# A change to a kernel

A Trainium2 kernel in raw Bass. Each change is traced through the code before it is run; then its result is given, and at the end why.

## The inputs

The reference program's inputs, by name, type and shape:

~~~text
x: float32 [10000, 512]
src: int32 [20000]
dst: int32 [20000]
L0_gnn_Wl0: float32 [512, 512]
L0_gnn_bl0: float32 [512]
L0_gnn_Wr0: float32 [512, 512]
L0_gnn_a0: float32 [512]
L0_gnn_Wl1: float32 [512, 512]
L0_gnn_bl1: float32 [512]
L0_gnn_Wr1: float32 [512, 512]
L0_gnn_a1: float32 [512]
L0_gnn_Wl2: float32 [512, 512]
L0_gnn_bl2: float32 [512]
L0_gnn_Wr2: float32 [512, 512]
L0_gnn_a2: float32 [512]
L0_ffn_Wr: float32 [512, 8]
L0_ffn_br: float32 [8]
L0_ffn_W1: float32 [8, 512, 64]
L0_ffn_b1: float32 [8, 64]
L0_ffn_W2: float32 [8, 64, 512]
L0_ffn_b2: float32 [8, 512]
~~~

## The kernel

This version passes the check below. Parts that the changes do not touch are left out, as marked.

~~~python
from contextlib import ExitStack
import concourse.bass as bass
from concourse import mybir
ALU = mybir.AluOpType
ACT = mybir.ActivationFunctionType
AX = mybir.AxisListType
F32 = mybir.dt.float32
F32R = mybir.dt.float32r
BF16 = mybir.dt.bfloat16
I32 = mybir.dt.int32
U32 = mybir.dt.uint32
P = 128
EPS = 1e-5
FAR = 1 << 22
def at(i, c, ring):
    return i * ring + c, c % ring, i + c // ring
def build(nc, x, src, dst, Wl, bl, Wr, al, Wg, bg, W1, b1, W2, b2, out):
    N, D = x.shape
    E = src.shape[0]
    X = W1.shape[0]
    F = W1.shape[2]
    C = D // P
    LAYERS = len(Wl)
# ... lines 24 to 27 left out
    PAIRS = NT // 2
# ... lines 29 to 32 left out
    def uses(slot):
        return PAIRS + (slot == 0)
    y_d = nc.dram_tensor("y_rows", (NT * P, D), F32, kind="Internal").ap()
    s_d = nc.dram_tensor("sum_rows", (ET * P + 1, D), F32, kind="Internal").ap()
    with ExitStack() as ctx:
        def sb(name, shape, dt=F32):
            return ctx.enter_context(nc.sbuf_tensor(name, shape, dt))
        def pb(name, shape, dt=F32):
            return ctx.enter_context(nc.psum_tensor(name, shape, dt))
        def sem(name):
            return ctx.enter_context(nc.semaphore(name))
        def sems(name, n):
            return [sem(f"{name}{k}") for k in range(n)]
        res = sb("res", [P, NT, D])
        wy_at = nc.sbuf_base
        wy = sb("wy", [P, C, D])
        wz = sb("wz", [P, C, D])
        rows = sb("rows", [P, 4, D])
        outs = sb("outs", [P, 4, D])
        xTs = sb("xTs", [P, 2, C, P])
        hTs_at = nc.sbuf_base
# ... lines 54 to 83 stand in the diff
        onehot = hTs1.bitcast(BF16).rearrange("p (g n) -> p g n", g=4)
        mendM = hTs1[:, 0:2 * ET].rearrange("p (b t) -> p b t", b=2)
        openlo = [hTs1[:, 320:320 + P], outs[:, 3, 320:320 + P]]
        loT = outs[:, 3, 0:ET]
        hiT = outs[:, 3, ET:2 * ET]
        counts, colsum, starts, work = (outs[:, 2, 80 * k:80 * k + NT] for k in range(4))
        dstT = outs[:, 2, 320:320 + ET]
        def tmp(k, n=P):
# ... lines 92 to 98 stand in the diff
            return tmp(flts[name][b])
        psT = [pb(f"psT{s}", [P, D]) for s in range(2)]
        psY = [pb(f"psY{s}", [P, D]) for s in range(2)]
        psS = [pb(f"psS{s}", [P, D]) for s in range(2)]
        psH = pb("psH", [P, D])
        psM = pb("psM", [P, D])
        ids_pad = sem("ids_pad")
# ... lines 106 to 111 stand in the diff
        lists_ps = sem("lists_ps")
        lists_set = sem("lists_set")
        plan_in = sem("plan_in")
        plan_ps = sem("plan_ps")
        plan_rp = sem("plan_rp")
        plan_hf = sem("plan_hf")
        plan_done = sem("plan_done")
        wy_in = sem("wy_in")
        wz_in = sem("wz_in")
        bvec_in = sem("bvec_in")
        avec_in = sem("avec_in")
        x_in = sems("x_in", 2)
        xe_in = sems("xe_in", 2)
        ix_n = sems("ix_n", 2)
        node_in = sems("node_in", 2)
        vchain = sem("vchain")
        xn_ready = sems("xn_ready", 2)
        xT_ps = sems("xT_ps", 2)
        xT_sb = sems("xT_sb", 2)
        xT_kept = sems("xT_kept", 2)
        y_ps = sems("y_ps", 2)
        y_sb = sems("y_sb", 2)
# ... lines 134 to 139 stand in the diff
        edge_in = sems("edge_in", 4)
        hi_set = sems("hi_set", 4)
        lo_set = sems("lo_set", 4)
        sel_set = sems("sel_set", 4)
        seg_ps = sems("seg_ps", 4)
        seg_sb = sems("seg_sb", 4)
        seg_st = sems("seg_st", 4)
        xT_back = sems("xT_back", 2)
        z_ps = sems("z_ps", 2)
        z_sb = sems("z_sb", 2)
        mend_in = sem("mend_in")
        mend_g = sem("mend_g")
        mend_ps = sem("mend_ps")
        mend_add = sem("mend_add")
        mend_st = sem("mend_st")
        lg_ps = sems("lg_ps", 2)
        lg_sb = sems("lg_sb", 2)
        p_sb = sems("p_sb", 2)
        cw_set = sems("cw_set", 2)
        hg_sb = sems("hg_sb", 2)
        cw_ps = sems("cw_ps", 2)
        cw_sb = sems("cw_sb", 2)
        hT_ps = sems("hT_ps", 2)
        hT_sb = sems("hT_sb", 2)
        o_ps = sems("o_ps", 2)
        o_sb = sems("o_sb", 2)
        o_st = sems("o_st", 2)
        block = ctx.enter_context(nc.Block())
        def all_turns(eng, signals, rounds, step=1):
            for slot, s in enumerate(signals):
                eng.wait_ge(s, rounds * uses(slot) * step)
# ... lines 171 to 175 left out
        def each_pair(eng, step, fresh):
            for i in turns(eng, PAIRS, fresh):
                for c in range(2):
                    step(i, c)
            step(PAIRS, 0)
        def each_four(eng, step, fresh):
            for i in turns(eng, PAIRS, fresh):
                for c in range(4):
                    step(i, c)
            step(PAIRS, 0)
        def rows_of(t, n=P):
            return slice(t * P, t * P + n) if isinstance(t, int) else bass.ds(t * P, n)
        def kept(t, n=P):
# ... lines 189 to 197 stand in the diff
        def _(sp):
            def load_w(buf, w, signal):
                sp.dma_start(buf[:, :, :], w.rearrange("(c p) n -> p c n", p=P)).then_inc(signal, 16)
            def load_row(buf, v, signal):
                sp.dma_start(buf[:, :], v.partition_broadcast(P)).then_inc(signal, 16)
            def store_y(i, c, k):
                t, s, n = at(i, c, 2)
                sp.wait_ge(y_sb[s], k * uses(s) + n + 1)
                sp.dma_start(y_d[rows_of(t)], outs[:, s, :]).then_inc(y_st[s], 16)
            sp.wait_ge(ids_pad, 2)
            for name, v in (("src", src), ("dst", dst)):
                sp.dma_start(int_rows(name, 0), v[0:P * P].rearrange("(t p) -> t p", p=P)).then_inc(ids_in, 16)
                sp.dma_start(int_rows(name, 1)[0:EB - 1], v[P * P:E - ER].rearrange("(t p) -> t p", p=P))\
                  .then_inc(ids_in, 16)
# ... lines 212 to 217 stand in the diff
            load_row(bvec, bl[0], bvec_in)
# ... lines 219 to 225 stand in the diff
                sp.wait_ge(seg_sb[g], l * uses(g) + n + 1)
                sp.dma_start(s_d[rows_of(t)], outs[:, g, :]).then_inc(seg_st[g], 16)
            for l in range(LAYERS):
                if l > 0:
                    all_turns(sp, xn_ready, l + 1)
                    load_row(avec, al[l], avec_in)
                each_four(sp, lambda i, c: store_seg(i, c, l), l == 0)
                for g in range(4):
                    sp.wait_ge(seg_ps[g], (l + 1) * uses(g))
                if l + 1 < LAYERS:
                    load_w(wy, Wl[l + 1], wy_in)
                else:
                    for e in range(X):
                        sp.dma_start(wy[:, :, e * F:(e + 1) * F], W1[e].rearrange("(c p) f -> p c f", p=P))\
                          .then_inc(wy_in, 16)
                for g in range(4):
                    sp.wait_ge(seg_st[g], 16 * (l + 1) * uses(g))
                starts_d = s_d[0:ET * P].rearrange("(t p) d -> t p d", p=P)[:, 0, :]
                for b, r in BLOCKS:
                    sp.dma_start(rows[0:r, b, :], starts_d[b * P:b * P + r]).then_inc(mend_in, 16)
                all_turns(sp, z_sb, l + 1)
                if l + 1 < LAYERS:
                    load_w(wz, Wr[l + 1], wz_in)
                    load_row(bvec, bl[l + 1], bvec_in)
                    each_pair(sp, lambda i, c: store_y(i, c, l + 1), False)
                else:
                    load_w(wz, W2.rearrange("e f d -> (e f) d"), wz_in)
                    load_row(bvec, b1.rearrange("e f -> (e f)"), bvec_in)
            def store_out(i, c, r=P):
                t, s, n = at(i, c, 2)
# ... lines 256 to 267 stand in the diff
            all_turns(sp, o_st, 1, 16)
            sp.wait_ge(zero_st, 16)
        @block.gpsimd
        def _(pool):
            pool.memset(int_rows("src", 1), 0).then_inc(ids_pad, 1)
            pool.memset(int_rows("dst", 1), -1).then_inc(ids_pad, 1)
            pool.iota(iota[:, :], pattern=[[1, P]], base=0, channel_multiplier=0,
                      allow_small_or_imprecise_dtypes=True).then_inc(const_set, 1)
            pool.memset(ident[:, :], 0.0).then_inc(const_set, 1)
            pool.memset(hTs0[:, 0:2 * P], 1.0).then_inc(const_set, 1)
            pool.memset(hTs0[:, 2 * P:3 * P], 0.0).then_inc(const_set, 1)
            pool.memset(zeros[0:1, :], 0.0).then_inc(zero_set, 1)
            pool.wait_ge(const_set, 4)
            pool.affine_select(out=ident[:, :], in_=ident[:, :], compare_op=ALU.not_equal, fill=1.0, base=0,
                               pattern=[[-1, P]], channel_multiplier=1).then_inc(const_set, 1)
            pool.affine_select(out=lower, in_=lower, compare_op=ALU.is_gt, fill=0.0, base=0,
                               pattern=[[1, P]], channel_multiplier=-1).then_inc(const_set, 1)
            pool.memset(first[0:1, :], 1.0).then_inc(const_set, 1)
# ... lines 286 to 305 stand in the diff
                t, g, n = at(i, c, 4)
                used = l * uses(g) + n
                pool.wait_ge(lo_set[g], used)
                pool.tensor_copy(ixe[:, g:g + 1], col(srcT, t)).then_inc(ix_e[g], 1)
                pool.wait_ge(ix_e[g], used + 1)
# ... lines 311 to 320 stand in the diff
                                        in_offset=bass.IndirectOffsetOnAxis(ap=ixn[:, s:s + 1], axis=0),
                                        bounds_check=i + (ZERO + c)).then_inc(node_in[s], 16)
            for l in range(LAYERS):
                if l == 0:
                    pool.wait_ge(lists_set, 1)
# ... lines 326 to 332 left out
                for b, r in BLOCKS:
                    pool.indirect_dma_start(out=rows[0:r, 2 + b, :], out_offset=None, in_=s_d,
                                            in_offset=bass.IndirectOffsetOnAxis(ap=ixf[0:r, b:b + 1], axis=0),
# ... lines 336 to 338 left out
                for b, r in BLOCKS:
                    pool.wait_ge(mend_add, 2 * l + b + 1)
                    pool.indirect_dma_start(out=s_d, out_offset=bass.IndirectOffsetOnAxis(
                                                ap=ixf[0:r, 2 + b:3 + b], axis=0),
                                            in_=rows[0:r, 2 + b, :], in_offset=None,
                                            bounds_check=ZERO, oob_is_err=False).then_inc(mend_st, 16)
                pool.wait_ge(mend_st, 32 * (l + 1))
                if l + 1 < LAYERS:
# ... lines 347 to 360 stand in the diff
                for c in range(C):
                    mm = pe.transpose(dest[:, c * P:(c + 1) * P], tile[:, c * P:(c + 1) * P], ident[:, :])
                if signal is not None:
                    mm.then_inc(signal, 1)
            def product(dest, xT, w, signal=None, last=True):
                for c in range(C):
# ... lines 367 to 373 stand in the diff
                    mm = pe.transpose(psS[b][:, k * P:k * P + r], flt_rows(name, b)[0:r, :], ident[0:r, 0:r])
                mm.then_inc(lists_ps, 1)
            def x_transpose(i, c, k):
                t, s, n = at(i, c, 2)
                pe.wait_ge(xn_ready[s], k * uses(s) + n + 1)
                pe.wait_ge(xT_kept[s], k * uses(s) + n)
                transposes(psT[s], rows[:, 2 + s, :], xT_ps[s])
            def y_product(i, c, k):
# ... lines 382 to 384 left out
                product(psY[s][:, :], xTs[:, s], wy, y_ps[s])
# ... lines 386 to 422 left out
            def segment_sum(i, c, l):
                t, g, n = at(i, c, 4)
                used = l * uses(g) + n
                before = (g + 2) % 4
                pe.wait_ge(seg_sb[before], l * uses(before) + n + (g >= 2))
                pe.wait_ge(sel_set[g], used + 1)
                pe.wait_ge(hi_set[g], used + 1)
                pe.wait_ge(lo_set[g], used + 1)
# ... lines 431 to 433 left out
            for l in range(LAYERS):
# ... lines 435 to 449 left out
                for b, r in BLOCKS:
                    for kb, kr in BLOCKS:
                        mm = pe.matmul(psS[b][0:r, :], mendM[0:kr, kb, b * P:b * P + r], rows[0:kr, kb, :],
                                       start=(kb == 0), stop=(kb == 1))
                    mm.then_inc(mend_ps, 1)
            def x_turn(i, c):
                t, s, n = at(i, c, 2)
# ... lines 457 to 506 stand in the diff
        def _(act):
            def copy(o, i_, signal):
                act.activation(o, i_, ACT.Copy).then_inc(signal, 1)
            def keep_xT(i, c, k):
                t, s, n = at(i, c, 2)
                act.wait_ge(xT_ps[s], k * uses(s) + n + 1)
                act.wait_ge(y_ps[s], k * uses(s) + n)
                copy(xTs[:, s].rearrange("p c n -> p (c n)"), psT[s][:, :], xT_sb[s])
                copy(kept(t), psT[s][:, :], xT_kept[s])
            def take_y(i, c, k):
                t, s, n = at(i, c, 2)
                act.wait_ge(y_ps[s], k * uses(s) + n + 1)
# ... lines 519 to 524 left out
            def high(i, c, l):
# ... lines 526 to 535 left out
            for l in range(LAYERS):
# ... lines 537 to 559 left out
                high(PAIRS - 1, 2, l)
                take_sums(PAIRS - 1, 1, l)
                high(PAIRS - 1, 3, l)
                give_xT(PAIRS, 0, l)
                take_sums(PAIRS - 1, 2, l)
                high(PAIRS, 0, l)
                take_sums(PAIRS - 1, 3, l)
                take_sums(PAIRS, 0, l)
            def take_xT(i, c):
                t, s, n = at(i, c, 2)
                act.wait_ge(xT_ps[s], LAYERS * uses(s) + n + 1)
                act.wait_ge(y_ps[s], LAYERS * uses(s) + n)
                copy(xTs[:, s].rearrange("p c n -> p (c n)"), psT[s][:, :], xT_sb[s])
# ... lines 573 to 602 stand in the diff
            done = [0]
            def link(ins):
                done[0] += 1
                ins.then_inc(vchain, 1)
                dve.wait_ge(vchain, done[0])
            def linker(tile, per):
                k = [0]
                base = done[0]
                def one(ins):
                    k[0] += 1
                    ins.then_inc(vchain, 1)
                    dve.wait_ge(vchain, tile * per + (base + k[0]))
                    assert k[0] <= per
                return one
# ... lines 617 to 623 stand in the diff
                dve.tensor_scalar(int_rows("hi", b)[0:r], int_rows("dst", b)[0:r], 7, None,
                                  ALU.arith_shift_right).then_inc(vchain, 1)
                dve.tensor_copy(flt_rows("dst", b)[0:r], int_rows("dst", b)[0:r]).then_inc(vchain, 1)
                dve.tensor_copy(flt_rows("src", b)[0:r], int_rows("src", b)[0:r]).then_inc(vchain, 1)
            done[0] += 8
            dve.wait_ge(vchain, done[0])
            for b, r in BLOCKS:
                val, dstf = flt_rows("val", b), flt_rows("dst", b)
                dve.tensor_copy(flt_rows("lo", b)[0:r], int_rows("lo", b)[0:r]).then_inc(vchain, 1)
                dve.tensor_copy(flt_rows("hi", b)[0:r], int_rows("hi", b)[0:r]).then_inc(vchain, 1)
                dve.memset(val[0:r, 0:1], 0.0).then_inc(vchain, 1)
                dve.tensor_copy(op[0:r, b, DST:DST + 1], dstf[0:r, 0:1]).then_inc(vchain, 1)
                dve.tensor_tensor(val[0:r, 1:P], dstf[0:r, 1:P], dstf[0:r, 0:P - 1], ALU.not_equal)\
                   .then_inc(vchain, 1)
            done[0] += 10
            dve.wait_ge(vchain, done[0])
            for b, r in BLOCKS:
                val = flt_rows("val", b)
                dve.tensor_copy(op[0:r, b, LO:LO + 1], flt_rows("lo", b)[0:r, 0:1]).then_inc(vchain, 1)
                dve.tensor_copy(op[0:r, b, HI:HI + 1], flt_rows("hi", b)[0:r, 0:1]).then_inc(vchain, 1)
                dve.tensor_tensor(val[0:r, 1:P], val[0:r, 1:P], iota[0:r, 1:P], ALU.mult).then_inc(vchain, 1)
            done[0] += 6
            dve.wait_ge(vchain, done[0])
            for b, r in BLOCKS:
                val = flt_rows("val", b)
                link(dve.tensor_tensor_scan(flt_rows("head", b)[0:r], val[0:r], val[0:r], 0.0,
                                            ALU.max, ALU.max))
            dve.sem_inc(rows_set, 1)
            dve.wait_ge(lists_ps, 2)
            for b, r in BLOCKS:
                for k, table in enumerate((srcT[:, :], loT, hiT, headT[:, :])):
                    dve.tensor_copy(table[:, b * P:b * P + r], psS[b][:, k * P:k * P + r]).then_inc(vchain, 1)
# ... lines 656 to 674 stand in the diff
                moments(s, rows[:, s, :], linker(t, 2))
# ... lines 676 to 682 stand in the diff
                dve.tensor_scalar(onehot[:, g, 0:P], iota[:, :], col(loT, t), None, ALU.is_equal)\
                   .then_inc(oh_set[g], 1)
                dve.tensor_scalar(onehot[:, g, P:P + NT], iota[:, 0:NT], col(hiT, t), None, ALU.is_equal)\
                   .then_inc(oh_set[g], 1)
            norm_x(0, 0)
# ... lines 688 to 696 left out
            def make_plan():
# ... lines 698 to 719 left out
                for b, r in BLOCKS:
# ... lines 721 to 731 left out
                    link(dve.tensor_scalar(mendM[0:r, b, :], psM[0:r, 2 * P:2 * P + ET], o(DST), o(BEGUN),
                                           ALU.is_equal, ALU.mult))
                dve.sem_inc(plan_done, 1)
            def take_z(i, c, l):
                t, s, n = at(i, c, 2)
                dve.wait_ge(z_ps[s], l * uses(s) + n + 1)
                dve.tensor_tensor(kept(t), psY[s][:, :], bvec[:, :], ALU.add).then_inc(z_sb[s], 1)
            def select(i, c, l):
                t, g, n = at(i, c, 4)
                dve.wait_ge(seg_ps[g], l * uses(g) + n)
                dve.tensor_scalar(sel[:, g, :], iota[:, :], col(headT, t), None, ALU.is_equal)\
                   .then_inc(sel_set[g], 1)
            def low(i, c, l):
                t, g, n = at(i, c, 4)
# ... lines 746 to 762 stand in the diff
                dve.wait_ge(bvec_in, 16 * (l + 1))
                for e in range(2):
                    select(0, e, l)
                    low(0, e, l)
                for i in turns(dve, PAIRS - 1, l == 0):
                    for c in range(2):
                        take_z(i, c, l)
                        for e in (2 * c + 2, 2 * c + 3):
                            select(i, e, l)
                            low(i, e, l)
                take_z(PAIRS - 1, 0, l)
                for e in (2, 3):
                    select(PAIRS - 1, e, l)
                    low(PAIRS - 1, e, l)
                take_z(PAIRS - 1, 1, l)
                select(PAIRS, 0, l)
                low(PAIRS, 0, l)
                take_z(PAIRS, 0, l)
                dve.wait_ge(mend_g, 32 * (l + 1))
                for b, r in BLOCKS:
                    dve.wait_ge(mend_ps, 2 * l + b + 1)
                    dve.tensor_tensor(rows[0:r, 2 + b, :], rows[0:r, 2 + b, :], psS[b][0:r, :], ALU.add)\
                       .then_inc(mend_add, 1)
                dve.wait_ge(avec_in, 16 * (l + 1))
                all_turns(dve, z_sb, l + 1)
# ... lines 788 to 866 stand in the diff
def kernel(**inputs):
    import numpy as _np
    import concourse.bacc as _bacc
    from concourse import mybir as _mybir
    from concourse.bass_utils import run_bass_kernel_spmd as _run
# ... lines 872 to 883 left out
~~~

## The check

Each version is built for the chip and then run in the instruction-level simulator with its race detector on. The run must end, and the outputs must be finite and agree with the reference within bounds. A version can fail by a data race, a semaphore race, a deadlock, NaN or inf, wrong values, a read of memory that it has not written, or a refusal by the build. The simulator fills memory that was never written with NaN and refuses most reads of bytes that still belong to an earlier tile. The race detector takes semaphore waits and drains, with what follows from them, as order. Queue order serves between TensorE's matmuls and transposes, except in the row-tile case below; on another engine it does not order a compute instruction's write after an earlier compute instruction's read, whatever the distance. It also counts as data races, when nothing orders them, two engines on one PSUM bank and 32-partition quadrant, reads included; two matmuls from different row tiles of one tiling mode into one bank and quadrant; and two Pool instructions in which different Q7 cores both read or both write the same 16 partitions, the cores being counted from each operand's start partition. A wait on an engine's compute instruction covers its earlier compute instructions. Most reads of SBUF or PSUM bytes last written under another tensor's name are refused, padding included.

## Change 1, to the kernel above

~~~diff
--- before.py
+++ after.py
@@ -54,30 +54,29 @@
         hTs = sb("hTs", [P, 2, C, P])
         bvec = sb("bvec", [P, D])
         avec = sb("avec", [P, D])
-        b2s = sb("b2s", [X, D])
+        b2s = sb("b2s", [4 * X, D], F32R)
         ident = sb("ident", [P, P])
         iota = sb("iota", [P, P])
+        lists_at = nc.sbuf_base
         lists = sb("lists", [P, 2 * ET])
         nodeI = sb("nodeI", [P, NT], I32)
         rdeg = sb("rdeg", [P, NT])
-        ixe = sb("ixe", [P, 4], I32)
-        ixn = sb("ixn", [P, 2], I32)
-        ixf = sb("ixf", [P, 4], I32)
+        small = sb("small", [P, 12])
+        ixe, ixn, ixf = (small[:, k:k + n].bitcast(I32) for k, n in ((0, 4), (4, 2), (6, 4)))
+        half, scrap = small[:, 10:11], small[0:1, 11:12]
         wgs = sb("wgs", [P, C, X])
         bgs = sb("bgs", [P, X])
-        half = sb("half", [P, 1])
-        scrap = sb("scrap", [1, 1])
-        st = sb("st", [P, 2, 12])
-        sm = sb("sm", [P, 2, 4 * X])
-        LG, PR, TOP, CW = (X * k for k in range(4))
-        smi = sb("smi", [P, 8], U32)
+        st = sb("st", [P, 2, 17])
+        sm = sb("sm", [P, 2, 8 * X])
+        LG, EX, TOP, CW, HIGH, LOW = (X * k for k in (0, 1, 2, 3, 4, 6))
+        STAT, MEAN, VAR, RSTD, SHIFT, LOWEST, SUM, INV, IDX, TOPW = 0, 6, 7, 8, 9, 10, 11, 12, 13, 15
         op = sb("op", [P, 2, 8])
         LO, HI, DST, START, HEAD, BEGUN, NEXT, PREV = range(8)
         hTs0 = hTs[:, 0].rearrange("p c n -> p (c n)")
         hTs1 = hTs[:, 1].rearrange("p c n -> p (c n)")
         srcT = lists[:, 0:ET].bitcast(I32)
         headT = lists[:, ET:2 * ET]
-        cwT = lists[0:X, 0:2 * P].rearrange("e (s p) -> e s p", s=2)
+        cwT = nc.alloc_sbuf_tensor_at("cwT", [4 * X, 2, P], F32R, offset=lists_at)
         parts = nc.alloc_sbuf_tensor_at("parts", [P, 2, 2, D], F32R, offset=wy_at)
         sel = nc.alloc_sbuf_tensor_at("sel", [P, 4, P], F32R, offset=hTs_at)
         lower, ones, first = (hTs[:, 0, k, :] for k in range(3))
@@ -92,7 +91,12 @@
             return res[:, NT - 8 + k // 4, (k % 4) * P:(k % 4) * P + n]
         ints = {"src": (0, 1), "dst": (2, 3), "lo": (4, 5), "hi": (6, 7)}
         flts = {"src": (8, 9), "lo": (10, 11), "hi": (12, 13), "head": (14, 15), "dst": (16, 17), "val": (18, 19)}
+        smi = lists[:, 2 * P:2 * P + 8].bitcast(U32)
         zeros = tmp(24, D)
+        b2raw = tmp(20, D)[0:4 * X]
+        b2high = tmp(28, D)[0:4 * X]
+        group = outs[0:4 * X, 0, 0:1].bitcast(I32)
+        is_low, is_high = outs[0:4 * X, 0, 1:2], outs[0:4 * X, 0, 2:3]
         def int_rows(name, b):
             return tmp(ints[name][b]).bitcast(I32)
         def flt_rows(name, b):
@@ -106,6 +110,8 @@
         ids_in = sem("ids_in")
         const_set = sem("const_set")
         small_in = sem("small_in")
+        b2_in = sem("b2_in")
+        b2_set = sem("b2_set")
         zero_set = sem("zero_set")
         zero_st = sem("zero_st")
         rows_set = sem("rows_set")
@@ -134,6 +140,7 @@
         y_st = sems("y_st", 2)
         var_in = sems("var_in", 2)
         rstd_in = sems("rstd_in", 2)
+        shift_in = sems("shift_in", 2)
         oh_set = sems("oh_set", 4)
         oh_used = sems("oh_used", 4)
         ix_e = sems("ix_e", 4)
@@ -189,9 +196,9 @@
             return res[0:n, t, :] if isinstance(t, int) else res[0:n, bass.ds(t, 1), :].rearrange("p a d -> p (a d)")
         def col(table, t):
             return table[:, t:t + 1] if isinstance(t, int) else table[:, bass.ds(t, 1)]
-        def load_x(eng, i, c, ring, rounds, signal):
+        def load_x(eng, i, c, ring, read, rounds, signal):
             t, s, n = at(i, c, 2)
-            eng.wait_ge(xn_ready[s], rounds * uses(s) + n)
+            eng.wait_ge(read[s], rounds * uses(s) + n)
             r = NR if isinstance(t, int) and t == NT - 1 else P
             eng.dma_start(ring[0:r, s, :], x[rows_of(t, r)]).then_inc(signal[s], 16)
         @block.sync
@@ -212,6 +219,8 @@
                 sp.dma_start(int_rows(name, 1)[EB - 1:EB, 0:ER], v[E - ER:E].rearrange("(t p) -> t p", p=ER))\
                   .then_inc(ids_in, 16)
             load_w(wy, Wl[0], wy_in)
+            for k in range(4):
+                sp.dma_start(b2raw[k * X:(k + 1) * X, :], b2).then_inc(b2_in, 16)
             sp.wait_ge(zero_set, 1)
             sp.dma_start(s_d[ZERO:ZERO + 1], zeros[0:1, :]).then_inc(zero_st, 16)
             load_w(wz, Wr[0], wz_in)
@@ -219,7 +228,6 @@
             load_row(avec, al[0], avec_in)
             load_row(bgs, bg, small_in)
             sp.dma_start(wgs[:, :, :], Wg.rearrange("(c p) n -> p c n", p=P)).then_inc(small_in, 16)
-            sp.dma_start(b2s[:, :], b2).then_inc(small_in, 16)
             each_pair(sp, lambda i, c: store_y(i, c, 0), True)
             def store_seg(i, c, l):
                 t, g, n = at(i, c, 4)
@@ -256,12 +264,12 @@
                 sp.wait_ge(o_sb[s], n + 1)
                 sp.dma_start(out[rows_of(t, r)], kept(t, r)).then_inc(o_st[s], 16)
             for c in range(4):
-                load_x(sp, 0, c, outs, LAYERS, xe_in)
+                load_x(sp, 0, c, outs, var_in, 1, xe_in)
             for i in turns(sp, PAIRS - 2, True):
                 for c in range(2):
-                    load_x(sp, i, c + 4, outs, LAYERS, xe_in)
+                    load_x(sp, i, c + 4, outs, var_in, 1, xe_in)
                     store_out(i, c)
-            load_x(sp, PAIRS, 0, outs, LAYERS, xe_in)
+            load_x(sp, PAIRS, 0, outs, var_in, 1, xe_in)
             for c in range(4):
                 store_out(PAIRS - 2, c)
             store_out(PAIRS, 0, NR)
@@ -286,20 +294,22 @@
             for b, r in BLOCKS:
                 pool.iota(op[:, b, START:START + 1], pattern=[[0, 1]], base=b * P * P, channel_multiplier=P,
                           allow_small_or_imprecise_dtypes=True).then_inc(const_set, 1)
-            pool.memset(half[:, :], -0.5).then_inc(const_set, 1)
-            pool.wait_ge(const_set, 10)
+            pool.iota(group, pattern=[[0, 1]], base=0, channel_multiplier=1).then_inc(const_set, 1)
+            pool.memset(half, -0.5).then_inc(const_set, 1)
+            pool.wait_ge(const_set, 11)
             def rstd(i, c, k):
                 t, s, n = at(i, c, 2)
                 pool.wait_ge(var_in[s], k * uses(s) + n + 1)
-                pool.tensor_tensor(st[:, s, 8:9], st[:, s, 7:8], half[:, :], ALU.pow).then_inc(rstd_in[s], 1)
-            load_x(pool, 0, 0, rows, 0, x_in)
-            load_x(pool, 0, 1, rows, 0, x_in)
+                pool.tensor_tensor(st[:, s, RSTD:RSTD + 1], st[:, s, VAR:VAR + 1], half, ALU.pow)\
+                    .then_inc(rstd_in[s], 1)
+            load_x(pool, 0, 0, rows, xn_ready, 0, x_in)
+            load_x(pool, 0, 1, rows, xn_ready, 0, x_in)
             for i in turns(pool, PAIRS - 1, True):
                 for c in range(2):
                     rstd(i, c, 0)
-                    load_x(pool, i, c + 2, rows, 0, x_in)
+                    load_x(pool, i, c + 2, rows, xn_ready, 0, x_in)
             rstd(PAIRS - 1, 0, 0)
-            load_x(pool, PAIRS, 0, rows, 0, x_in)
+            load_x(pool, PAIRS, 0, rows, xn_ready, 0, x_in)
             rstd(PAIRS - 1, 1, 0)
             rstd(PAIRS, 0, 0)
             def gather_edge(i, c, l):
@@ -311,10 +321,10 @@
                 pool.indirect_dma_start(out=rows[:, g, :], out_offset=None, in_=y_d,
                                         in_offset=bass.IndirectOffsetOnAxis(ap=ixe[:, g:g + 1], axis=0),
                                         bounds_check=i + (NT * P - 1 + c)).then_inc(edge_in[g], 16)
-            def gather_node(i, c, l):
+            def gather_node(i, c, l, read=xn_ready):
                 t, s, n = at(i, c, 2)
                 used = l * uses(s) + n
-                pool.wait_ge(xn_ready[s], uses(s) + used)
+                pool.wait_ge(read[s], (uses(s) if read is var_in else (l + 1) * uses(s)) + n)
                 pool.tensor_copy(ixn[:, s:s + 1], col(nodeI, t)).then_inc(ix_n[s], 1)
                 pool.wait_ge(ix_n[s], used + 1)
                 pool.indirect_dma_start(out=rows[:, s, :], out_offset=None, in_=s_d,
@@ -347,14 +357,20 @@
                     each_pair(pool, lambda i, c: gather_node(i, c, l), l == 0)
             gather_node(0, 0, LAYERS - 1)
             gather_node(0, 1, LAYERS - 1)
+            def scale_shift(i, c):
+                t, s, n = at(i, c, 2)
+                rstd(i, c, 1)
+                pool.wait_ge(rstd_in[s], uses(s) + n + 1)
+                pool.scalar_tensor_tensor(st[:, s, SHIFT:SHIFT + 1], st[:, s, MEAN:MEAN + 1], -1.0,
+                                          st[:, s, RSTD:RSTD + 1], ALU.mult, ALU.mult).then_inc(shift_in[s], 1)
             for i in turns(pool, PAIRS - 1, True):
                 for c in range(2):
-                    rstd(i, c, 1)
-                    gather_node(i, c + 2, LAYERS - 1)
-            rstd(PAIRS - 1, 0, 1)
-            gather_node(PAIRS, 0, LAYERS - 1)
-            rstd(PAIRS - 1, 1, 1)
-            rstd(PAIRS, 0, 1)
+                    scale_shift(i, c)
+                    gather_node(i, c + 2, LAYERS - 1, var_in)
+            scale_shift(PAIRS - 1, 0)
+            gather_node(PAIRS, 0, LAYERS - 1, var_in)
+            scale_shift(PAIRS - 1, 1)
+            scale_shift(PAIRS, 0)
         @block.tensor
         def _(pe):
             def transposes(dest, tile, signal=None):
@@ -367,7 +383,7 @@
                     mm = pe.matmul(dest, xT[:, c, :], w[:, c, :], start=(c == 0), stop=(last and c == C - 1))
                 if signal is not None:
                     mm.then_inc(signal, 1)
-            pe.wait_ge(const_set, 9)
+            pe.wait_ge(const_set, 10)
             pe.wait_ge(rows_set, 1)
             for b, r in BLOCKS:
                 for k, name in enumerate(("src", "lo", "hi", "head")):
@@ -457,50 +473,59 @@
                 pe.wait_ge(xn_ready[s], LAYERS * uses(s) + n + 1)
                 pe.wait_ge(xT_sb[s], LAYERS * uses(s) + n)
                 transposes(psT[s], rows[:, 2 + s, :], xT_ps[s])
-            def router_and_up(i, c, first=False):
+            def router(i, c, first=False):
                 t, s, n = at(i, c, 2)
                 pe.wait_ge(xT_sb[s], LAYERS * uses(s) + n + 1)
                 _, so, no = at(i, c - 1, 2)
                 if not first:
-                    pe.wait_ge(cw_sb[so], no + 1)
+                    pe.wait_ge(lg_sb[so], no + 1)
                 product(psM[:, 0:X], xTs[:, s], wgs, lg_ps[s])
+            def up(i, c):
+                t, s, n = at(i, c, 2)
                 pe.wait_ge(hg_sb[s], n)
                 product(psY[s][:, :], xTs[:, s], wy, y_ps[s])
-            def hidden_turn(i, c):
-                t, s, n = at(i, c, 2)
+            def hidden_turn(i, c, first=False):
+                t, s, n = at(i, c, 2)
+                _, so, no = at(i, c - 1, 2)
+                pe.wait_ge(hg_sb[s], n + 1)
+                if not first:
+                    pe.wait_ge(hT_sb[so], no + 1)
+                    pe.wait_ge(cw_sb[so], no + 1)
+                transposes(psS[0], outs[:, 2 + s, :], hT_ps[s])
                 pe.wait_ge(cw_set[s], n + 1)
-                pe.transpose(psM[0:X, P:2 * P], sm[:, s, CW:CW + X], ident[:, :]).then_inc(cw_ps[s], 1)
-                pe.wait_ge(hg_sb[s], n + 1)
-                pe.wait_ge(hT_sb[s], n)
-                transposes(psS[s], outs[:, 2 + s, :], hT_ps[s])
+                pe.transpose(psS[1][0:4 * X, 0:P], sm[:, s, HIGH:HIGH + 4 * X], ident[:, :])\
+                  .then_inc(cw_ps[s], 1)
             def down(i, c, first=False):
                 t, s, n = at(i, c, 2)
                 _, so, no = at(i, c - 1, 2)
                 if not first:
                     pe.wait_ge(o_sb[so], no + 1)
                 pe.wait_ge(hT_sb[s], n + 1)
+                product(psH[:, :], hTs[:, s], wz, last=False)
                 pe.wait_ge(cw_sb[s], n + 1)
-                product(psH[:, :], hTs[:, s], wz, last=False)
                 pe.matmul(psH[:, :], cwT[:, s, :], b2s[:, :], start=False, stop=True).then_inc(o_ps[s], 1)
             pe.wait_ge(wy_in, 16 * (LAYERS + X))
             pe.wait_ge(wz_in, 16 * (LAYERS + 1))
-            pe.wait_ge(small_in, 48)
+            pe.wait_ge(small_in, 32)
+            pe.wait_ge(b2_set, 1)
             x_turn(0, 0)
             x_turn(0, 1)
-            router_and_up(0, 0, True)
-            hidden_turn(0, 0)
-            x_turn(0, 2)
-            router_and_up(0, 1)
-            down(0, 0, True)
+            router(0, 0, True)
+            up(0, 0)
             for i in turns(pe, PAIRS - 1, True):
                 for c in (1, 2):
-                    hidden_turn(i, c)
-                    x_turn(i, c + 2)
-                    router_and_up(i, c + 1)
-                    down(i, c)
-            hidden_turn(PAIRS - 1, 1)
-            router_and_up(PAIRS, 0)
-            down(PAIRS - 1, 1)
+                    start = isinstance(i, int) and c == 1
+                    x_turn(i, c + 1)
+                    router(i, c)
+                    hidden_turn(i, c - 1, start)
+                    up(i, c)
+                    down(i, c - 1, start)
+            x_turn(PAIRS - 1, 2)
+            for c in (1, 2):
+                router(PAIRS - 1, c)
+                hidden_turn(PAIRS - 1, c - 1)
+                up(PAIRS - 1, c)
+                down(PAIRS - 1, c - 1)
             hidden_turn(PAIRS, 0)
             down(PAIRS, 0)
         @block.scalar
@@ -573,30 +598,40 @@
             def exps(i, c):
                 t, s, n = at(i, c, 2)
                 act.wait_ge(lg_sb[s], n + 1)
-                act.activation(sm[:, s, PR:PR + X], sm[:, s, LG:LG + X], ACT.Exp, bias=st[:, s, 9:10],
-                               accum_out=st[:, s, 10:11]).then_inc(p_sb[s], 1)
+                act.activation(sm[:, s, EX:EX + X], sm[:, s, LG:LG + X], ACT.Exp, scale=-1.0,
+                               bias=st[:, s, LOWEST:LOWEST + 1], accum_out=st[:, s, SUM:SUM + 1])\
+                   .then_inc(p_sb[s], 1)
+            def norm(i, c):
+                t, s, n = at(i, c, 2)
+                act.wait_ge(shift_in[s], n + 1)
+                act.activation(rows[:, 2 + s, :], kept(t), ACT.Identity, scale=st[:, s, RSTD:RSTD + 1],
+                               bias=st[:, s, SHIFT:SHIFT + 1]).then_inc(xn_ready[s], 1)
             def take_hT(i, c):
                 t, s, n = at(i, c, 2)
                 act.wait_ge(o_ps[s], n)
+                act.wait_ge(hT_ps[s], n + 1)
+                copy(hTs[:, s].rearrange("p c n -> p (c n)"), psS[0][:, :], hT_sb[s])
                 act.wait_ge(cw_ps[s], n + 1)
-                copy(cwT[:, s, :], psM[0:X, P:2 * P], cw_sb[s])
-                act.wait_ge(hT_ps[s], n + 1)
-                copy(hTs[:, s].rearrange("p c n -> p (c n)"), psS[s][:, :], hT_sb[s])
+                copy(cwT[:, s, :], psS[1][0:4 * X, 0:P], cw_sb[s])
             all_turns(act, z_ps, LAYERS)
             act.wait_ge(mend_ps, 2 * LAYERS)
+            norm(0, 0)
+            norm(0, 1)
             take_xT(0, 0)
             take_xT(0, 1)
             exps(0, 0)
-            take_hT(0, 0)
-            take_xT(0, 2)
-            exps(0, 1)
+            norm(0, 2)
             for i in turns(act, PAIRS - 1, True):
                 for c in (1, 2):
-                    take_hT(i, c)
-                    take_xT(i, c + 2)
-                    exps(i, c + 1)
+                    take_xT(i, c + 1)
+                    exps(i, c)
+                    take_hT(i, c - 1)
+                    norm(i, c + 2)
+            take_xT(PAIRS - 1, 2)
+            exps(PAIRS - 1, 1)
+            take_hT(PAIRS - 1, 0)
+            exps(PAIRS, 0)
             take_hT(PAIRS - 1, 1)
-            exps(PAIRS, 0)
             take_hT(PAIRS, 0)
         @block.vector
         def _(dve):
@@ -617,7 +652,7 @@
             def copy(o, i_):
                 return dve.tensor_copy(o, i_)
             dve.wait_ge(ids_in, 96)
-            dve.wait_ge(const_set, 9)
+            dve.wait_ge(const_set, 10)
             for b, r in BLOCKS:
                 dve.tensor_scalar(int_rows("lo", b)[0:r], int_rows("dst", b)[0:r], P - 1, None,
                                   ALU.bitwise_and).then_inc(vchain, 1)
@@ -656,19 +691,25 @@
             done[0] += 8
             dve.wait_ge(vchain, done[0])
             dve.sem_inc(lists_set, 1)
+            dve.wait_ge(b2_in, 64)
+            link(dve.tensor_scalar(group, group, 3, 1, ALU.arith_shift_right, ALU.bitwise_and))
+            link(copy(is_low, group))
+            link(dve.tensor_scalar(is_high, is_low, -1.0, 1.0, ALU.mult, ALU.add))
+            link(copy(b2high.bitcast(F32R), b2raw))
+            link(dve.tensor_tensor(b2raw, b2raw, b2high, ALU.subtract))
+            link(dve.tensor_scalar(b2raw, b2raw, is_low, None, ALU.mult))
+            dve.scalar_tensor_tensor(b2s[:, :], b2high, is_high, b2raw, ALU.mult, ALU.add).then_inc(b2_set, 1)
             def carry():
-                dve.memset(scrap[:, :], 0.0)
+                dve.memset(scrap, 0.0)
             def moments(s, node_rows, one):
                 carry()
-                one(dve.bn_stats(st[:, s, 0:6], node_rows))
+                one(dve.bn_stats(st[:, s, STAT:STAT + 6], node_rows))
                 carry()
-                one(dve.bn_aggr(st[:, s, 6:8], st[:, s, 0:6]))
-                dve.tensor_scalar(st[:, s, 7:8], st[:, s, 7:8], EPS, None, ALU.add).then_inc(var_in[s], 1)
-            def normed(i, c, k, node_rows):
-                t, s, n = at(i, c, 2)
-                dve.wait_ge(rstd_in[s], k * uses(s) + n + 1)
-                dve.tensor_scalar(rows[:, 2 + s, :], node_rows, st[:, s, 6:7], st[:, s, 8:9],
-                                  ALU.subtract, ALU.mult).then_inc(xn_ready[s], 1)
+                one(dve.bn_aggr(st[:, s, MEAN:MEAN + 2], st[:, s, STAT:STAT + 6]))
+                variance(s)
+            def variance(s):
+                var = st[:, s, VAR:VAR + 1]
+                dve.tensor_scalar(var, var, EPS, None, ALU.add).then_inc(var_in[s], 1)
             def norm_x(i, c):
                 t, s, n = at(i, c, 2)
                 dve.wait_ge(x_in[s], 16 * (n + 1))
@@ -676,7 +717,9 @@
             def norm_x_end(i, c):
                 t, s, n = at(i, c, 2)
                 dve.wait_ge(xT_ps[s], n)
-                normed(i, c, 0, rows[:, s, :])
+                dve.wait_ge(rstd_in[s], n + 1)
+                dve.tensor_scalar(rows[:, 2 + s, :], rows[:, s, :], st[:, s, MEAN:MEAN + 1],
+                                  st[:, s, RSTD:RSTD + 1], ALU.subtract, ALU.mult).then_inc(xn_ready[s], 1)
             def one_hot(i, c):
                 t, g, n = at(i, c, 4)
                 dve.wait_ge(oh_used[g], n)
@@ -746,17 +789,15 @@
                 dve.wait_ge(hi_set[g], l * uses(g) + n + 1)
                 dve.tensor_tensor(parts[:, g % 2, 1, :], rows[:, g, :], parts[:, g % 2, 0, :].bitcast(F32),
                                   ALU.subtract).then_inc(lo_set[g], 1)
-            def sage(i, c, k, rows_out, out_op, one):
-                t, s, n = at(i, c, 2)
+            def next_x(i, c, k):
+                t, s, n = at(i, c, 2)
+                one = linker(t, 2)
                 dve.wait_ge(node_in[s], 16 * ((k - 1) * uses(s) + n + 1))
                 dve.wait_ge(xT_ps[s], k * uses(s) + n)
                 a, v = rows[:, s, :], rows[:, 2 + s, :]
                 one(dve.scalar_tensor_tensor(a, a, col(rdeg, t), kept(t), ALU.mult, ALU.add))
                 one(dve.scalar_tensor_tensor(v, a, 0.0, avec[:, :], ALU.min, ALU.mult))
-                out_op(dve.scalar_tensor_tensor(rows_out, a, 0.0, v, ALU.max, ALU.add))
-            def next_x(i, c, k):
-                t, s, n = at(i, c, 2)
-                sage(i, c, k, rows[:, 2 + s, :], lambda ins: ins.then_inc(xn_ready[s], 1), linker(t, 2))
+                dve.scalar_tensor_tensor(v, a, 0.0, v, ALU.max, ALU.add).then_inc(xn_ready[s], 1)
             for l in range(LAYERS):
                 if l == 0:
                     make_plan()
@@ -788,79 +829,111 @@
                 if l + 1 < LAYERS:
                     each_pair(dve, lambda i, c: next_x(i, c, l + 1), False)
                     done[0] += 2 * NT
-            def residual(i, c, one):
-                t, s, n = at(i, c, 2)
-                a = rows[:, s, :]
-                dve.wait_ge(xe_in[s], 16 * (n + 1))
-                sage(i, c, LAYERS, a, one, one)
-                one(dve.tensor_tensor(kept(t), a, outs[:, s, :], ALU.add))
-                moments(s, kept(t), one)
-            def norm_end(i, c):
-                t, s, n = at(i, c, 2)
-                normed(i, c, 1, kept(t))
-            def logits(i, c, one):
-                t, s, n = at(i, c, 2)
-                dve.wait_ge(lg_ps[s], n + 1)
-                one(dve.tensor_tensor(sm[:, s, LG:LG + X], psM[:, 0:X], bgs[:, :], ALU.add))
-                one(dve.tensor_reduce(st[:, s, 9:10], sm[:, s, LG:LG + X], AX.X, ALU.max))
-                dve.tensor_scalar(st[:, s, 9:10], st[:, s, 9:10], -1.0, None, ALU.mult).then_inc(lg_sb[s], 1)
-            def weights(i, c, one):
-                t, s, n = at(i, c, 2)
-                dve.wait_ge(p_sb[s], n + 1)
-                dve.wait_ge(cw_ps[s], n)
-                p, top = sm[:, s, PR:PR + X], sm[:, s, TOP:TOP + X]
-                one(dve.reciprocal(st[:, s, 11:12], st[:, s, 10:11]))
-                one(dve.tensor_scalar(p, p, st[:, s, 11:12], None, ALU.mult))
-                carry()
-                one(dve.max(top, p))
-                carry()
-                one(dve.max_index(smi[:, :], top, p))
-                one(dve.tensor_copy(st[:, s, 9:11], smi[:, 0:2]))
-                one(dve.tensor_scalar(sm[:, s, LG:LG + X], iota[:, 0:X], st[:, s, 10:11],
-                                      top[:, 1:2], ALU.is_equal, ALU.mult))
-                one(dve.tensor_scalar(p, iota[:, 0:X], st[:, s, 9:10], top[:, 0:1], ALU.is_equal, ALU.mult))
-                dve.tensor_tensor(sm[:, s, CW:CW + X], p, sm[:, s, LG:LG + X], ALU.add).then_inc(cw_set[s], 1)
-                dve.wait_ge(cw_set[s], n + 1)
-            def hidden(i, c, one):
-                t, s, n = at(i, c, 2)
-                h = outs[:, 2 + s, :]
-                h3 = h.rearrange("p (e f) -> p e f", e=X)
-                dve.wait_ge(y_ps[s], LAYERS * uses(s) + n + 1)
-                dve.wait_ge(hT_ps[s], n)
-                one(dve.tensor_tensor(h, psY[s][:, :], bvec[:, :], ALU.add))
-                dve.scalar_tensor_tensor(h3, h3, 0.0, sm[:, s, CW:CW + X].unsqueeze(2).to_broadcast([P, X, F]),
-                                         ALU.max, ALU.mult).then_inc(hg_sb[s], 1)
+            def experts(i, c, steps, ahead=True, own=True):
+                step, after = steps
+                t, s, n = at(i, c, 2)
+                ta, _, na = at(i, c + 2, 2)
+                a, v, q = rows[:, s, :], rows[:, 2 + s, :], outs[:, s, :]
+                def stat(k, size=1):
+                    return st[:, s, k:k + size]
+                def gate(k, size=X):
+                    return sm[:, s, k:k + size]
+                if own:
+                    dve.wait_ge(lg_ps[s], n + 1)
+                    k_lg = step(dve.scalar_tensor_tensor(gate(LG), psM[:, 0:X], -1.0, bgs[:, :],
+                                                         ALU.mult, ALU.subtract))
+                if ahead:
+                    dve.wait_ge(node_in[s], 16 * ((LAYERS - 1) * uses(s) + na + 1))
+                    k_a = step(dve.scalar_tensor_tensor(a, a, col(rdeg, ta), kept(ta), ALU.mult, ALU.add))
+                if own:
+                    after(k_lg)
+                    dve.tensor_reduce(stat(LOWEST), gate(LG), AX.X, ALU.min).then_inc(lg_sb[s], 1)
+                if ahead:
+                    after(k_a)
+                    dve.wait_ge(xT_ps[s], LAYERS * uses(s) + na)
+                    step(dve.scalar_tensor_tensor(v, a, 0.0, avec[:, :], ALU.min, ALU.mult))
+                    dve.wait_ge(xe_in[s], 16 * (na + 1))
+                    k_q = step(dve.scalar_tensor_tensor(q, a, 0.0, q, ALU.max, ALU.add))
+                if own:
+                    dve.wait_ge(p_sb[s], n + 1)
+                    step(dve.reciprocal(stat(INV), stat(SUM)))
+                    carry()
+                    k_top = step(dve.max(gate(TOP), gate(EX)))
+                if ahead:
+                    after(k_q)
+                    k_x = step(dve.tensor_tensor(kept(ta), q, v, ALU.add))
+                if own:
+                    after(k_top)
+                    step(dve.tensor_scalar(stat(TOPW, 2), sm[:, s, TOP:TOP + 2], stat(INV), None, ALU.mult))
+                    carry()
+                    k_idx = step(dve.max_index(smi[:, :], gate(TOP), gate(EX)))
+                if ahead:
+                    after(k_x)
+                    carry()
+                    k_bn = step(dve.bn_stats(stat(STAT, 6), kept(ta)))
+                if own:
+                    after(k_idx)
+                    k_cast = step(dve.tensor_copy(stat(IDX, 2), smi[:, 0:2]))
+                if ahead:
+                    after(k_bn)
+                    carry()
+                    k_var = step(dve.bn_aggr(stat(MEAN, 2), stat(STAT, 6)))
+                if own:
+                    after(k_cast)
+                    step(dve.tensor_scalar(gate(LG), iota[:, 0:X], stat(IDX), stat(TOPW), ALU.is_equal, ALU.mult))
+                    k_one = step(dve.tensor_scalar(gate(EX), iota[:, 0:X], stat(IDX + 1), stat(TOPW + 1),
+                                                   ALU.is_equal, ALU.mult))
+                if ahead:
+                    after(k_var)
+                    variance(s)
+                if own:
+                    after(k_one)
+                    k_cw = step(dve.tensor_tensor(gate(CW), gate(LG), gate(EX), ALU.add))
+                    h = outs[:, 2 + s, :]
+                    h3 = h.rearrange("p (e f) -> p e f", e=X)
+                    dve.wait_ge(y_ps[s], LAYERS * uses(s) + n + 1)
+                    dve.wait_ge(hT_ps[s], n)
+                    k_h = step(dve.tensor_tensor(h, psY[s][:, :], bvec[:, :], ALU.add))
+                    high, low = (gate(k, 2 * X).rearrange("p (g e) -> p g e", g=2) for k in (HIGH, LOW))
+                    twice = gate(CW).unsqueeze(1).to_broadcast([P, 2, X])
+                    after(k_cw)
+                    dve.wait_ge(cw_ps[s], n)
+                    k_high = step(dve.tensor_copy(high.bitcast(F32R), twice))
+                    after(k_h)
+                    dve.scalar_tensor_tensor(h3, h3, 0.0, gate(CW).unsqueeze(2).to_broadcast([P, X, F]),
+                                             ALU.max, ALU.mult).then_inc(hg_sb[s], 1)
+                    after(k_high)
+                    dve.tensor_tensor(low, twice, high, ALU.subtract).then_inc(cw_set[s], 1)
             def finish(i, c):
                 t, s, n = at(i, c, 2)
                 dve.wait_ge(o_ps[s], n + 1)
                 dve.tensor_tensor(kept(t), psH[:, :], kept(t), ALU.add).then_inc(o_sb[s], 1)
+            def numbered(turn, per, base):
+                made = [0]
+                def step(ins):
+                    made[0] += 1
+                    assert made[0] <= per
+                    ins.then_inc(vchain, 1)
+                    return made[0]
+                def after(k):
+                    dve.wait_ge(vchain, turn * per + (base + k))
+                return step, after
+            AHEAD, OWN = 6, 9
             dve.wait_ge(bvec_in, 16 * (LAYERS + 1))
-            dve.wait_ge(small_in, 48)
-            residual(0, 0, link)
-            norm_end(0, 0)
-            residual(0, 1, link)
-            norm_end(0, 1)
-            logits(0, 0, link)
-            residual(0, 2, link)
-            weights(0, 0, link)
-            norm_end(0, 2)
-            hidden(0, 0, link)
-            LINKS = 2 + 6 + 7 + 1
+            dve.wait_ge(small_in, 32)
+            for t in range(2):
+                experts(0, t - 2, numbered(t, AHEAD, done[0]), own=False)
+            done[0] += 2 * AHEAD
+            experts(0, 0, numbered(0, AHEAD + OWN, done[0]))
+            done[0] += AHEAD + OWN
             for i in turns(dve, PAIRS - 1, True):
                 for c in (1, 2):
-                    one = linker(2 * i + (c - 1), LINKS)
-                    logits(i, c, one)
-                    residual(i, c + 2, one)
-                    weights(i, c, one)
-                    norm_end(i, c + 2)
-                    hidden(i, c, one)
+                    experts(i, c, numbered(2 * i + (c - 1), AHEAD + OWN, done[0]))
                     finish(i, c - 1)
-            done[0] += LINKS * 2 * (PAIRS - 1)
-            for i, c in ((PAIRS - 1, 1), (PAIRS, 0)):
-                logits(i, c, link)
-                weights(i, c, link)
-                hidden(i, c, link)
-                finish(i, c - 1)
+            done[0] += 2 * (PAIRS - 1) * (AHEAD + OWN)
+            for c in (1, 2):
+                experts(PAIRS - 1, c, numbered(c - 1, OWN, done[0]), ahead=False)
+                finish(PAIRS - 1, c - 1)
             finish(PAIRS, 0)
 _INS = ["x", "src", "dst"] + [f"L0_gnn_{k}{l}" for l in range(3) for k in ("Wl", "bl", "Wr", "a")] \
     + [f"L0_ffn_{k}" for k in ("Wr", "br", "W1", "b1", "W2", "b2")]
~~~

### Trace

Step 1. The hunks, in diff order:
- Buffers: `b2s` becomes [4X, D] F32R. `small` [P,12] holds `ixe`, `ixn`, `ixf`, `half`, `scrap`. `st` is 17 wide and `sm` is 8X wide. `cwT` becomes a separate F32R tensor at `lists_at`.
- Temporaries: `smi` moves into `lists`, `b2raw`/`b2high` into `res`, and `group`/`is_low`/`is_high` into `outs` slot 0.
- Semaphores `b2_in`, `b2_set`, `shift_in` are new. `load_x` takes a `read` semaphore.
- SP: four loads of `b2`; expert-phase x loads wait on `var_in`.
- Pool: `iota(group)`, const_set target 11, `gather_node(..., read)`, and `scale_shift`.
- PE: `router`, `up`, a `hidden_turn` on psS[0]/psS[1], and a reordered loop.
- ACT: `norm`, negated `exps`, a new order.
- DVE: b2 split, `variance`, `next_x`, and `experts` with `numbered`, `AHEAD, OWN = 6, 9`.

Step 2. Does the const_set count still hold? Pool increments: iota 1, ident 2, ones 3, lower 4, two selects 5 and 6, `first` 7, two START iotas 8 and 9, `group` 10, `half` 11. DVE waits for 10, which includes `group`; Pool waits for 11 before `half` is read.

Step 3. Are the b2 temporaries free? `tmp(20, D)` is `res` row NT-3, `zeros` is row NT-2, `tmp(28, D)` is row NT-1, and the last list temporary (19) is in row NT-4. They are disjoint. The four loads add 64 to `b2_in`, and DVE waits 64. Each DVE instruction of the block whose result a later one reads goes through `link`. ACT's later writes of `outs[:, 0]` need y_ps, which needs xn_ready from DVE instructions issued after this block. The order is closed.

Step 4. Is the split right numerically? Partitions 0..31 are four groups of 8. `sm` HIGH fills groups 0 and 1, LOW groups 2 and 3. `group` is (p>>3)&1, so groups 1 and 3 hold the low part of b2 and groups 0 and 2 the high part. All four products appear once. Both F32R operands are written as F32R: `b2s` by DVE and `cwT` by ACT's copy.

Step 5. Does `cwT` clash with `smi`? `cwT` covers `lists` columns 0..255 on 32 partitions and `smi` columns 256..263. They do not overlap, and `srcT`/`headT` are last read in the layer loop, ahead of `act.wait_ge(mend_ps, 2 * LAYERS)`.

Step 6. SP's x loads now wait `var_in[s] >= uses(s) + n`, where layer 0 alone gives uses(s). Could the first load overwrite `outs` too early? SP has already waited `seg_st[g]` at 16*LAYERS*uses in the last layer, so the stores from `outs` are over. For tile 2, the wait is uses(0)+1, given by `variance` of tile 0, after `kept = q + v` has read `q`. This closes.

Step 7. Pool gathers of tile t+2 into `rows[:, s]` wait on the same `var_in` value, after DVE has read `a`. `scale_shift` waits `rstd_in` before reading RSTD. Tile t+2 cannot overwrite MEAN or RSTD under ACT's `norm(t)`, since DVE waits `xT_ps[s] >= LAYERS*uses + na`, which needs xn_ready of tile t. Whether Pool takes `scalar_tensor_tensor`, the Trainium skill does not say.

Step 8. PE/ACT order, first trips. PE: x0, x1, router0, up0, x2, router1, hidden_turn0, up1, down0. ACT: norm0, norm1, xT0, xT1, exps0, norm2, xT2, exps1, hT0, norm3. DVE: ahead0, ahead1, experts(0) with ahead 2, experts(1) with ahead 3, finish0. Router1 waits lg_sb of tile 0, which DVE gives early in experts(0). x2 waits norm2, which needs var_in of tile 2, given inside experts(0). hidden_turn0 needs hg_sb and cw_set of tile 0. No cycle appears on these trips. psS[0] and psS[1] are guarded by hT_sb and cw_sb of the previous tile; psM by lg_sb.

Step 9. Does `experts` fit its numbering? The helper is:
`made[0] += 1`
`assert made[0] <= per`
Ahead steps: k_a 1, `v` 2, k_q 3, k_x 4, k_bn 5, k_var 6. That equals AHEAD = 6, so the two calls with `own=False` pass: each ends at 6 of 6.

Step 10. Own steps, counting each `step(` under `if own:`: k_lg 1, reciprocal 2, k_top 3, TOPW scaling 4, k_idx 5, k_cast 6, the LG tensor_scalar 7, k_one 8, k_cw 9, k_h 10, k_high 11. OWN is 9. The `lg_sb`, `hg_sb` and `cw_set` instructions do not go through `step`, so they are not in the 11.

Step 11. Is there a call where the count stays within bounds? `experts(0, 0, numbered(0, AHEAD + OWN, done[0]))` has per = 15. By k_cw, 6 ahead steps and 9 own steps are made, total 15. The next, `k_h = step(dve.tensor_tensor(h, psY[s][:, :], bvec[:, :], ALU.add))`, makes 16, and `assert 16 <= 15` is false. The argument `ins` is built first, but the assertion then raises in Python while the vector block is being built. The middle trips have the same 17 against 15, and the tail calls have 11 against 9. None is conditional on data.

Step 12. Could `done[0]` or a left-out line widen `per`? `per` is an argument of the printed `numbered`, and `AHEAD, OWN = 6, 9` stands directly above the calls. Nothing between changes it.

Step 13. Remaining place: the softmax. LG holds negated logits, LOWEST their minimum, and exp(-LG + LOWEST) is exp(logit - max). The values are right.

Step 14. Weighing: the data paths, aliases and waits that were followed close, and the open point of the Pool operand form would also be met at build. The step count is certain on every schedule: the first full `experts` call makes 17 steps against a limit of 15 and trips the kernel's own assertion during construction, before any simulation. The forecast is a build that stops there.

Verdict before the run: the build refuses it (chance of passing: 3 in 100).

### Result

The version was refused by the build.

~~~text
ValueError: I-979: Engine Pool is invalid for TensorScalarPtr instruction. Must be DVE. A scalar_tensor_tensor runs only on the Vector engine (DVE), and the compiler refuses the program. Use nc.vector.scalar_tensor_tensor
  line 953, in kernel: build(nc, aps["x"], aps["src"], aps["dst"], gnn["Wl"], gnn["bl"], gnn["Wr"], gnn["a"],
  line 278, in build: @block.gpsimd
  line 368, in _: scale_shift(i, c)
  line 364, in scale_shift: pool.scalar_tensor_tensor(st[:, s, SHIFT:SHIFT + 1], st[:, s, MEAN:MEAN + 1], -1.0,
~~~

## Trying a fix

The message refuses Pool's `scalar_tensor_tensor` in `scale_shift` (reached from line 368, written at 364): it is lowered to `TensorScalarPtr`, which must be on DVE. Change 1 added that line to make `SHIFT` = -`MEAN` * `RSTD` for ACT's `norm`. Step 7 left this form open. The gpsimd block is built before the vector block, so the count of steps 10 and 11 never came up, yet it is wrong too: 11 own steps against `OWN` 9. A repair on Pool needs a form that Pool already takes, and `tensor_tensor` is one, as in `rstd`. Column 0 of `iota` is zero on every partition, so a subtraction gives -`MEAN`. Done ahead of `rstd`, it is covered by the existing `rstd_in` wait, after which one product remains. `OWN` becomes 11.

~~~diff
--- before.py
+++ after.py
@@ -360,8 +360,10 @@
             def scale_shift(i, c):
                 t, s, n = at(i, c, 2)
+                shift = st[:, s, SHIFT:SHIFT + 1]
+                pool.wait_ge(var_in[s], uses(s) + n + 1)
+                pool.tensor_tensor(shift, iota[:, 0:1], st[:, s, MEAN:MEAN + 1], ALU.subtract)
                 rstd(i, c, 1)
                 pool.wait_ge(rstd_in[s], uses(s) + n + 1)
-                pool.scalar_tensor_tensor(st[:, s, SHIFT:SHIFT + 1], st[:, s, MEAN:MEAN + 1], -1.0,
-                                          st[:, s, RSTD:RSTD + 1], ALU.mult, ALU.mult).then_inc(shift_in[s], 1)
+                pool.tensor_tensor(shift, shift, st[:, s, RSTD:RSTD + 1], ALU.mult).then_inc(shift_in[s], 1)
             for i in turns(pool, PAIRS - 1, True):
                 for c in range(2):
@@ -919,5 +921,5 @@
                     dve.wait_ge(vchain, turn * per + (base + k))
                 return step, after
-            AHEAD, OWN = 6, 9
+            AHEAD, OWN = 6, 11
             dve.wait_ge(bvec_in, 16 * (LAYERS + 1))
             dve.wait_ge(small_in, 32)
~~~

Both Pool instructions are plain `tensor_tensor` on all partitions, and need neither a new buffer nor a new semaphore. The early write of `SHIFT` follows `var_in` of its tile, which DVE gives only after `xT_ps` shows that `norm` of the slot's previous tile is over. With 6 + 11 = 17 the targets on `vchain` match the increments made. The main risk is a second fault in the large rewrite that no run has yet reached. Chance of passing: 75 in 100.

The patched version failed with a data race.

~~~text
RaceCondition: Single-core race (core 0)
WRITE(small) without proper synchronization with prior op WRITE(small) which is DVE instruction #2550, but this WRITE is only synchronized with DVE instructions through #2548.
Prior Instruction I-3343 : DVE Memset out=[dt.float32@small_set+11:[[12, 1], [1, 1]]] mode=Const constant=0 
Current Instruction I-3346 : DVE Memset wait:S[vchain]>=566 out=[dt.float32@small_set+11:[[12, 1], [1, 1]]] mode=Const constant=0 
~~~

### A second try, on top of the first

The first fault is gone: the build takes the two Pool instructions and the step count, and a race that the refusal hid now shows. Both instructions are `carry()`, the DVE memset of `scrap`, element 11 of `small`. In a turn of `experts` with both halves, `k_x` is followed by the `TOPW` scaling, a `carry()`, `max_index` as `k_idx`, then `after(k_x)` and the next `carry()`. With `k_x` as #2548, the scaling is #2549 and the first memset #2550, so the wait stops two short of it. Change 1 set this off by interleaving the halves. A repair can order the `carry()` ahead of `bn_stats` behind the one ahead of `max_index`. Waiting for `k_idx`, which also covers `k_x`, does that; without the own half, `k_x` stays. The other `carry()` calls follow `after(k_top)`, `after(k_bn)` or `p_sb`, which cover their predecessors.

~~~diff
--- before.py
+++ after.py
@@ -871,5 +871,5 @@
                     k_idx = step(dve.max_index(smi[:, :], gate(TOP), gate(EX)))
                 if ahead:
-                    after(k_x)
+                    after(k_idx if own else k_x)
                     carry()
                     k_bn = step(dve.bn_stats(stat(STAT, 6), kept(ta)))
~~~

`k_idx` is issued after the memset of #2550, so a wait for it covers that memset and `k_x` too, whose rows `bn_stats` reads. No increment is added, so 6 and 11 still hold, and `k_idx` waits for nothing issued later, so no deadlock arises. The other DVE steps were recounted and each has a wait over its inputs and over the earlier readers. What remains is a fault between engines or a numerical one, beyond the point this run reached. Chance of passing: 80 in 100.

The patched version passed the check.

The run confirms the patched version as a whole; it was not run on a chip. The first try removes the refusal. The last patch only quiets the check, since no value depended on the order of the two memsets of `scrap`; `bn_stats` now waits for `max_index`, an order added for `scrap` alone. The later `after(k_idx)` before `k_cast` is now redundant where both halves run. "The other `carry()` calls follow `after(k_top)`, `after(k_bn)` or `p_sb`" holds in `experts` only: those of `moments` follow waits made by `one`.

## Why change 1 failed

The rule comes from the message: "A scalar_tensor_tensor runs only on the Vector engine (DVE)". Before the change Pool computed only the `pow` of `rstd` on these statistics, a `tensor_tensor`, and DVE applied mean and rstd itself in `normed`.

The second rule is the check's: queue order does not order two writes on the Vector engine, so each `carry()` needs a wait that covers the one before it. Both memsets write 0.0 to the same element, so their order does not change its value; the detector reports the missing order all the same. Before the change `moments` and `weights` ran one after the other, and the instruction after each `carry()` went through `one`, whose wait covered that memset. `numbered` split the increment from the wait, and the two halves were interleaved around one shared `scrap`.

On a chip. The build refuses this version, so no program exists and nothing reaches a chip.

The trace in hindsight. The outcome, a refusal by the build, was forecast from the wrong cause. Step 7 met the deciding line and left open whether Pool takes `scalar_tensor_tensor`. The message settles that it does not. Step 11 is false in saying that "the assertion then raises in Python while the vector block is being built", and step 14 in saying that the first full `experts` call "trips the kernel's own assertion during construction": the build stopped earlier, in the Pool block. Step 2 also misnames two increments of `const_set`: the third comes from the memset of `lower` and `ones` together, and the fourth from the one that zeroes `first`. Its total of 11 holds. The count behind it, in steps 10 and 11, holds by the code; no run showed that assertion, and the patched version has 11. The trace did not examine whether one `carry()` is ordered behind the one before it. That was a second fault under the check, which the run of the first try reported.

To carry over. When a change puts a new kind of instruction on Pool, check first that the engine accepts that form, and rank build faults by which engine block is built first. An assertion in a later block cannot fire before a refusal that is raised while an earlier one is being built. When two chains on one engine are interleaved, check each scratch location that they share for a wait between its writes.
